# A change to a kernel

A Trainium2 kernel in raw Bass. Each change is traced through the code before it is run; then its result is given, and at the end why.

## The kernel

This version passes the check below. Parts that the changes do not touch are left out, as marked.

~~~python
from contextlib import ExitStack
import math
import concourse.bass as bass
from concourse import mybir
F32 = mybir.dt.float32
F32R = mybir.dt.float32r
BF16 = mybir.dt.bfloat16
U16 = mybir.dt.uint16
I16 = mybir.dt.int16
I32 = mybir.dt.int32
ACT = mybir.ActivationFunctionType
ALU = mybir.AluOpType
AX = mybir.AxisListType
P = 128
B, T, C = 8, 512, 256
KC = C // P
TJ = T // P
NF = 64
SHIFTS = [1 << s for s in range(9)]
TURN = 2.0 * math.pi
SIN_SCALE = 6.2831850
MAGIC = 1.5 * 2.0 ** 23
DCD, NEXP, H, NKEYS, KPH = 1024, 1024, 4, 64, 8
FC = DCD // P
NHI = NEXP // NKEYS
ROWS = 96
LQ = NKEYS // NHI
CANDS = 2 * KPH + 2 * (KPH - 2)
PICKED_ABOVE = 16.3
HEADS, FEAT = 16, 16
HEAD_ROWS = 32
LN_EPS = 1e-5
BIAS = {}
_at = 0
for _name, _n in (("v", C), ("z", C), ("proj", C), ("bd", C), ("f", P), ("gq", P), ("gz", P), ("id", P)):
    BIAS[_name] = (_at, _at + _n)
    _at += _n
NBIAS = _at
NGIVEN = BIAS["f"][1]
START = 1
class Named:
    pass
class ScanSignals:
    def __init__(self, sem, tag):
        self.all = [sem(f"{tag}_{n}") for n in (
            "stats_ready mv_ready var_eps rstd_ready xn_ready xT_psum xT_ready z_psum v_ready gs_ready "
            "f_psum whole_ready turns_ready wave_ready peak_ready peak_eps scale_ready y_ready y_psum "
            "proj_psum x_added "
        ).split()]
        (self.stats_ready, self.mv_ready, self.var_eps, self.rstd_ready, self.xn_ready, self.xT_psum,
         self.xT_ready, self.z_psum, self.v_ready, self.gs_ready, self.f_psum, self.whole_ready,
         self.turns_ready, self.wave_ready, self.peak_ready, self.peak_eps, self.scale_ready, self.y_ready,
         self.y_psum, self.proj_psum, self.x_added) = self.all
class FfnSignals:
    def __init__(self, sem, tag):
# ... lines 56 to 67 stand in the diff
        self.all = [sem(f"{tag}_{n}") for n in (
            "stats_ready mv_ready var_eps rstd_ready xn_ready qk_psum qk_ready squared var_ready "
            "head_dev rms_step scaled filled act_read dve_read masked "
            "y_psum y_copied y_turned den_step y_ready "
        ).split()]
        (self.stats_ready, self.mv_ready, self.var_eps, self.rstd_ready, self.xn_ready, self.qk_psum,
         self.qk_ready, self.squared, self.var_ready, self.head_dev, self.rms_step, self.scaled,
         self.filled, self.act_read, self.dve_read, self.masked,
         self.y_psum, self.y_copied, self.y_turned, self.den_step,
         self.y_ready) = self.all
def spread(ap, axis, n):
    out = ap.unsqueeze(axis)
    shape = list(out.shape)
    shape[axis] = n
    return out.to_broadcast(shape)
def setup(nc, w, io, sem):
    with ExitStack() as ctx:
        def tmp(name, shape, dt=F32):
            return ctx.enter_context(nc.sbuf_tensor(name, shape, dt))
        bank = [ctx.enter_context(nc.psum_tensor(f"setup_bank{i}", [P, 512], F32)) for i in range(4)]
        scan_loaded, loaded = sem("scan_loaded"), sem("loaded")
        consts_set, signals_open = sem("consts_set"), sem("signals_open")
        ident_ready = sem("ident_ready")
        steps = sem("pool_steps")
        job_done, job_out = sem("job_done"), sem("job_out")
        rows_loaded, upper_made = sem("rows_loaded"), sem("upper_made")
        bias_cleared, bias_moved = sem("bias_cleared"), sem("bias_moved")
        features_cleared = sem("features_cleared")
        outw = tmp("outw", [P, C])
        freqw = tmp("freqw", [P, 4, NF])
        attnw = tmp("attnw", [P, KC, 2 * C])
        outwT = tmp("outwT", [P, KC, P])
        attnqT = tmp("attnqT", [P, KC, C])
        bq_col, bo_col, id_col = tmp("bq_col", [P, KC]), tmp("bo_col", [P, KC]), tmp("id_col", [P, KC])
        ffq = tmp("ffq", [P, KC, H, 2, NKEYS])
        ffqT = tmp("ffqT", [P, H, C])
        keys = tmp("keys_rows", [P, 2, P])
        keysT = tmp("keysT", [P, 2, P])
        de = tmp("de_rows", [P, FC, C])
        wrow = tmp("wrow", [P, 4, 2, C])
        brow = tmp("brow", [1, NBIAS])
        rest = tmp("rest", [1, NBIAS])
        parts = tmp("parts", [1, 3, NBIAS], BF16)
        fq_row = tmp("fq_row", [1, NF])
        bias_rows = [
            (brow[0:1, BIAS["v"][0]:BIAS["v"][1]], io.attn_b[C:2 * C].unsqueeze(0)),
            (brow[0:1, BIAS["z"][0]:BIAS["z"][1]], io.out_b.unsqueeze(0)),
            (brow[0:1, BIAS["proj"][0]:BIAS["proj"][1]], io.proj_b.unsqueeze(0)),
            (brow[0:1, BIAS["bd"][0]:BIAS["bd"][1]], io.bd.unsqueeze(0)),
            (fq_row[:], io.freq_b.unsqueeze(0)),
        ]
        scan_loads = [
            (outw[:], io.out_W), (freqw[:], io.freq_W.rearrange("(k p) n -> p k n", p=P)),
            (attnw[:], io.attn_W.rearrange("(k p) n -> p k n", p=P)),
# ... lines 122 to 135 left out
        for k in range(KC):
            for q in range(2):
                loads.append((ffq[:, k, :, q, :], io.ffn_Wq[k * P:(k + 1) * P, q * C:(q + 1) * C]
                              .rearrange("p (h n) -> p h n", h=H)))
# ... lines 140 to 165 left out
        for k in range(KC):
            turned(keys[:, k, :], keysT[:, k, :])
            for h in range(H):
                turned(ffq[:, k, h].rearrange("p q n -> p (q n)"), ffqT[:, h, k * P:(k + 1) * P])
        for q in range(2):
            for h in range(H):
                rows = slice(q * NKEYS, (q + 1) * NKEYS)
                for k in range(KC):
                    jobs.append(([(ffqT[rows, h, k * P:(k + 1) * P],
                                   keysT[rows, h // 2, (h % 2) * NKEYS:(h % 2 + 1) * NKEYS])],
                                 P, wsim[:, k, (q * H + h) * NKEYS:(q * H + h + 1) * NKEYS], 1.0))
        wsim_made = len(jobs)
        deT_made = []
        for k in range(KC):
            for e in range(FC):
# ... lines 181 to 193 left out
        with nc.Block() as block:
            @block.sync
            def _(sp):
# ... lines 197 to 215 left out
                for y in range(2):
                    for a in range(8):
                        sp.dma_start(w.ue[16 * a:16 * a + 16, y:FC:2, :], ue[y, a]).then_inc(w.ue_loaded, 16)
# ... lines 219 to 221 left out
            def _(pool):
# ... lines 223 to 247 left out
                for h in range(H):
# ... lines 249 to 256 left out
                pool.wait_ge(steps, 4 + 2 * H)
# ... lines 258 to 283 left out
            def _(act):
                for dst, src in loads:
                    act.dma_start(dst, src, allow_slow_non_contiguous=True).then_inc(loaded, 16)
                act.wait_ge(steps, 4 + 2 * H)
# ... lines 288 to 300 left out
            def _(dve):
# ... lines 302 to 315 left out
                dve.tensor_scalar(brow[0:1, f0 + NF:f0 + 2 * NF], fq_row[:], 1.0 / TURN, 0.25,
                                  ALU.mult, ALU.add).then_inc(chain, 1)
# ... lines 318 to 345 left out
    S = w.scan_signals
# ... lines 347 to 354 left out
def scan_deviations(pool, w, r):
    S, rstd = w.scan_signals, w.scan_rstd
    for l in range(2):
        pool.wait_ge(S.mv_ready, r * (2 * TJ) + (l + 1) * TJ + START)
        pool.wait_ge(S.xn_ready, r * (2 * TJ) + START)
        pool.tensor_tensor(rstd[l][:], w.scan_mv[l][:, :, 1], w.eps[:, 0:TJ], ALU.add).then_inc(S.var_eps, 1)
# ... lines 361 to 363 left out
    S = w.scan_signals
# ... lines 365 to 377 left out
def ffn_deviations(pool, w, S, r):
    pool.wait_ge(S.xn_ready, r * TJ + START)
    pool.wait_ge(S.mv_ready, r * TJ + TJ + START)
    pool.tensor_tensor(w.rstd[:], w.mv[:, :, 1], w.eps[:, 0:TJ], ALU.add).then_inc(S.var_eps, 1)
# ... lines 382 to 393 left out
    S = w.attn_signals
# ... lines 395 to 400 left out
def attn_deviations(pool, w, r):
    S = w.attn_signals
    pool.wait_ge(S.xn_ready, r * TJ + START)
    pool.wait_ge(S.mv_ready, r * TJ + TJ + START)
    pool.tensor_tensor(w.rstd[:], w.mv[:, :, 1], w.eps[:, 0:TJ], ALU.add).then_inc(S.var_eps, 1)
    pool.wait_ge(S.var_eps, r + 1 + START)
    pool.tensor_tensor(w.rstd[:], w.rstd[:], w.minus_half[:, 0:TJ], ALU.pow).then_inc(S.rstd_ready, 1)
def attn_normalise(dve, w, r):
    S = w.attn_signals
# ... lines 410 to 413 left out
def scan_attention(nc, w, sem):
    with ExitStack() as ctx:
        def tmp(name, shape, dt=F32):
            return [ctx.enter_context(nc.sbuf_tensor(f"{name}{lane}", shape, dt)) for lane in range(2)]
# ... lines 418 to 425 left out
        whole, turns, wave = tmp("a_whole", [P, T]), tmp("a_turns", [P, T]), tmp("a_wave", [P, T])
        idle = tmp("a_idle", [P, 1])
        peak, scale = tmp("a_peak", [P, TJ]), tmp("a_scale", [P, TJ, 2])
        S = w.scan_signals
# ... lines 430 to 435 left out
        with nc.Block() as block:
            @block.vector
            def _(dve):
                for b in range(2, B):
                    dve.wait_ge(w.x_loaded[b], 16)
                def a_round(i, last):
# ... lines 442 to 444 left out
                    for s in range(NS):
# ... lines 446 to 449 left out
                        for l in range(2):
# ... lines 451 to 456 left out
                            dve.tensor_scalar(peak[l][:], peak[l][:], 1e-6, None, ALU.add).then_inc(S.peak_eps, 1)
# ... lines 458 to 469 left out
                        if last and s == 2:
                            ffn_moments(dve, w, w.ffn_signals["f1"], 0, range(0, 2))
                            ffn_moments(dve, w, w.ffn_signals["f1"], 0, range(2, 4))
# ... lines 473 to 476 left out
                    for l in range(2):
                        dve.wait_ge(S.proj_psum, nth(i, 1, 0, l) + START)
                        xs = w.x[:, bass.ds((i * 2 + l) * TJ, TJ), :].rearrange("p j c -> p (j c)")
                        dve.tensor_tensor(xs, zb[l][:], xs, ALU.add).then_inc(S.x_added, 1)
# ... lines 481 to 484 left out
            def _(pool):
# ... lines 486 to 496 left out
                ffn_deviations(pool, w, w.ffn_signals["f1"], 0)
            @block.tensor
            def _(pe):
# ... lines 500 to 519 left out
                with pe.Fori(0, ROUNDS) as i:
                    for l in range(2):
                        pe.wait_ge(S.xn_ready, i * (2 * TJ) + (l + 1) * TJ + START)
                        pe.wait_ge(S.x_added, i * 2 + START)
# ... lines 524 to 544 left out
                            mm.then_inc(S.f_psum, 1)
                            if l == 0 and s > 0:
                                for _ in range(3):
                                    pe.matmul(zb[l][:, 0:T], w.identb[:], spread(w.selb[:].rearrange("r h a l -> r (h a l)"), 1, 2),
                                              start=True, stop=True)
                                token_biases(l, "z", "gz" if more else None)
                        for l in range(2):
                            if s == 0:
                                pe.wait_ge(S.v_ready, nth(i, 1, 0, l) + START)
                            if l == 1 or s == 0:
                                token_biases(l, "z", "gz" if more else None)
                            pe.wait_ge(S.wave_ready, nth(i, NS, s, l) + START)
                            tokens(l, [wave[l]], [w.wz[:]], [w.gz[:]] if more else None, S.z_psum)
                    for l in range(2):
                        pe.wait_ge(S.y_ready, i * (2 * TJ) + (l + 1) * TJ + START)
                        turn_to(l, y[l], zb[l]).then_inc(S.y_psum, 1)
                    for l in range(2):
                        pe.wait_ge(S.xT_ready, nth(i, 2, 1, l) + START)
                        token_biases(l, "proj", None)
                        tokens(l, [xT[l][:, k, :] for k in range(KC)], [w.wproj[:, k, :] for k in range(KC)],
                               None, None).then_inc(S.proj_psum, 1)
            @block.scalar
            def _(act):
                with act.Fori(0, ROUNDS) as i:
                    act.activation(idle[0][:], w.eps[:, 0:1], ACT.Sin)
                    for l in range(2):
                        act.wait_ge(S.xT_psum, nth(i, 1, 0, l) + START)
                        act.activation(xT[l][:].rearrange("p k t -> p (k t)"), zb[l][:], ACT.Copy).then_inc(S.xT_ready, 1)
                    for l in range(2):
                        act.wait_ge(S.z_psum, halves(i, 0, l, 1) + START)
                        act.activation(v[l][:].rearrange("p j c -> p (j c)"), zb[l][:], ACT.Copy).then_inc(S.v_ready, 1)
                    for s in range(NS):
                        for l in range(2):
                            act.wait_ge(S.f_psum, nth(i, NS, s, l) + START)
                            act.activation(whole[l][:], fb[l][:], ACT.Copy, bias=MAGIC).then_inc(S.whole_ready, 1)
                        for l in range(2):
                            act.wait_ge(S.turns_ready, nth(i, NS, s, l) + START)
                            act.activation(wave[l][:], turns[l][:], ACT.Sin, scale=-SIN_SCALE).then_inc(S.wave_ready, 1)
                    for l in range(2):
                        act.wait_ge(S.y_psum, nth(i, 1, 0, l) + START)
                        act.activation(xT[l][:].rearrange("p k t -> p (k t)"), zb[l][:], ACT.Copy).then_inc(S.xT_ready, 1)
                ffn_normalise(act, w, w.ffn_signals["f1"], 0)
def experts_ffn(nc, w, io, sem, tag):
    with ExitStack() as ctx:
        def tmp(name, shape, dt=F32):
            return ctx.enter_context(nc.sbuf_tensor(f"{tag}_{name}", shape, dt))
        def psum(name, n):
            return ctx.enter_context(nc.psum_tensor(f"{tag}_{name}", [P, n], F32))
        G = TJ * H
        UNITS = 2 * FC
        TURN_X_IN = 4
        FIRST_OUT, RAMP_OUT, LATE_OUT = (0, 1), (4, 5), (6, 7, 2, 3)
        OUT_ORDER = FIRST_OUT + RAMP_OUT + LATE_OUT
# ... lines 598 to 604 stand in the diff
        hT = tmp("hT", [P, 2, KC, T], F32R)
        sim_row = tmp("sim", [P, TJ * 512])
        sim = sim_row[:].rearrange("p (t q h k) -> p t q h k", q=2, h=H, k=NKEYS)
        scoreT, digitsT = tmp("scoreT", [P, LQ, T]), tmp("digitsT", [P, LQ, T], BF16)
        digits = tmp("digits", [P, LQ, TJ, H, 2 * NHI], BF16)
        over_cols = tmp("over_cols", [P, TJ, 32])
        mixed = [mid[:, 0, :], mid[:, 1, :]]
        gated_at = [mid[:, f, :] for f in range(4)] + [E[:, 0, n, :] for n in range(2)] + mixed
        pairs = [gate[:], mid[:, 2:4, :]]
        hot_y = [E[:, 0, 2 * n:2 * n + 2].rearrange("p h t -> p (h t)").bitcast(BF16).rearrange(
            "p (h k j) -> p h k j", h=H, j=KPH) for n in range(2)]
        scores = scoreT[:].rearrange("p q (t h r) -> p q t h r", h=H, r=2 * NHI)
        ranking = digitsT[:].rearrange("p q t -> p (q t)").bitcast(F32).rearrange("p (n g i) -> p n g i", g=G, i=KPH)
        top, below, expo = ranking[:, 0:2], ranking[:, 2:4], ranking[:, 4:6]
        idx = tmp("idx", [P, 2, G, KPH], U16)
        spare = E[:, 1].rearrange("p h t -> p (h t)")
        half_codes = spare[:, 0:512].rearrange("p (h k n) -> p h k n", h=H, n=2)
        cand, marked, weight = (spare[:, 512 * n:512 * n + G * CANDS].rearrange("p (g c) -> p g c", g=G)
                                for n in (1, 2, 3))
        best, row_sum, beyond = ranking[:, 6], ranking[:, 7], tmp("beyond", [P, G, KPH])[:]
        count_code = tmp("count_code", [P, G, KPH], I16)
        total, ln_total, inv_total, offset, over, highest_sum = (tmp(n, [P, G]) for n in (
            "total", "ln_total", "inv_total", "offset", "over", "highest_sum"))
        idle, pause = tmp("idle", [P, 2]), tmp("pause", [P, 16])
        S = w.ffn_signals[tag]
        ROUNDS = B
        RANK_STEPS = 44
        readers = {"x": "both", "m": "act", "r": "act", "g": "both", "d": "both", "s": "act", "z": "dve",
                   "o": "dve", "S": "act", "R": "dve"}
        prepare = [("x", 0), ("m", 0), ("m", 1)]
        dense = [("g", 0), ("r", 0), ("r", 1), ("g", 1), ("r", 2), ("r", 3)] + [("g", f) for f in range(2, FC)]
        sparse = [("d", 0), ("s", 0), ("z", 0)] + [(n, 2 * c + p) for c in range(FC) for n in "SR" for p in range(2)]
        sparse.insert(len(sparse) - 1, ("o", 0))
        order = dense + sparse
        after = order.index(("R", 2 * TURN_X_IN + 1)) + 1
        each = order[:after] + prepare[:1] + order[after:] + prepare[1:]
        assert len(each) % 3 == 0
        steady = Turns(each, readers, prepare, each, S)
        final = Turns(order, readers, prepare, each, S)
        start = Turns(prepare, readers, [], [], S)
        def wide(turns, name):
            return two[turns.place(name)]
        def rects(x):
            return (x[:, :, 0:2 * KPH].rearrange("p g (i j) -> p g i j", j=KPH),
                    x[:, :, 2 * KPH:CANDS].rearrange("p g (i j) -> p g i j", j=2))
        with nc.Block() as block:
            @block.sync
            def _(sp):
                if tag == "f2":
                    for b in range(B):
                        sp.wait_ge(S.x_added, b + 1 + START)
                        sp.dma_start(io.out[b].rearrange("(j p) c -> p j c", p=P),
                                     w.x[:, b * TJ:(b + 1) * TJ, :]).then_inc(w.out_stored, 16)
                    sp.wait_ge(w.out_stored, 16 * B)
            @block.vector
            def _(dve):
# ... lines 661 to 666 left out
                def add_x(r):
                    dve.wait_ge(S.mix_used, r * FC + FC + START)
                    xs = w.x[:, bass.ds(r * TJ, TJ), :].rearrange("p j c -> p (j c)")
                    dve.tensor_tensor(xs, acc[:], xs, ALU.add).then_inc(S.x_added, 1)
                def a_round(i, turns, first, last):
# ... lines 672 to 680 left out
                    def highest(t):
# ... lines 682 to 686 left out
                        for q in range(2):
                            for h in range(H):
                                m = dve.max(top[:, q, t * H + h, :], sim[:, t, q, h, :])
                        link(("top", t), m)
                    def places(t):
                        need(("top", t))
                        carry_wait()
                        for q in range(2):
                            for h in range(H):
                                m = dve.max_index(idx[:, q, t * H + h, :], top[:, q, t * H + h, :], sim[:, t, q, h, :])
                        link(("idx", t), m)
                    def one_hot(t):
# ... lines 699 to 701 left out
                        lo = idx[:, 1, t * H:(t + 1) * H, ::-1]
                        link(("hot", t), dve.tensor_tensor(hot_y[t % 2], spread(w.iota_lo[:], 1, H),
                                                           spread(lo, 2, NKEYS), ALU.is_equal))
                    def half_code(t):
# ... lines 706 to 709 left out
                        link(("half", t), dve.scalar_tensor_tensor(
                            out=half_codes, in0=words[:, :, :, 2:4], scalar=2.0 ** 64, in1=words[:, :, :, 0:2],
                            op0=ALU.mult, op1=ALU.add))
                    def rank_code(t):
                        need(("half", t))
                        for h in range(H):
                            lo = half_codes[:, h].rearrange("p (q l) n -> p q l n", l=NHI)
                            m = dve.scalar_tensor_tensor(out=digits[:, :, t, h, NHI:], in0=lo[:, :, :, 1],
                                                         scalar=2.0 ** 32, in1=lo[:, :, :, 0], op0=ALU.mult, op1=ALU.add)
                        link(("code", t), m)
                    def gated(f):
                        dve.wait_ge(*turns.act_has_read(i, ("g", f)))
                        if f >= 6:
                            dve.wait_ge(S.mid_used, i * FC + OUT_ORDER.index(f - 6) + 1 + START)
                        dve.scalar_tensor_tensor(out=gated_at[f], in0=wide(turns, ("g", f))[:, T:2 * T],
                                                 scalar=w.bu[:, f:f + 1], in1=gate[:, f % 2, :],
                                                 op0=ALU.add, op1=ALU.mult).then_inc(S.dve_read, 1)
# ... lines 727 to 741 left out
                    link("highest_sum", dve.tensor_tensor(highest_sum[:], top[:, 0, :, 0], top[:, 1, :, 0], ALU.add))
                    half_code(TJ - 1)
                    for rect, xs, ys in zip(rects(cand), (top[:, 0, :, 0:2], top[:, 0, :, 2:KPH]),
                                            (top[:, 1], top[:, 1, :, 0:2])):
                        n, m = xs.shape[-1], ys.shape[-1]
                        link(("cand", m), dve.tensor_tensor(rect, spread(xs, 3, m), spread(ys, 2, n), ALU.add))
# ... lines 748 to 769 left out
                    with nc.allow_low_precision(reason="whole multiples of 2048 up to 16384"):
                        for rect, rows in zip(rects(cand), (slice(0, 2), slice(2, KPH))):
                            link(("count", rows.start), dve.tensor_reduce(count_code[:, :, rows], rect, AX.X, ALU.add))
                    need(("weight", 2))
                    for rect, rows in zip(rects(weight), (slice(0, 2), slice(2, KPH))):
                        link(("sum", rows.start), dve.tensor_reduce(row_sum[:, :, rows], rect, AX.X, ALU.add))
                    need(("sum", 2))
                    link("rows", dve.tensor_tensor(row_sum, row_sum, expo[:, 0], ALU.mult))
                    need(("count", 2))
                    link("hot_count", dve.tensor_tensor(hot_x, hot_x, spread(count_code[:].bitcast(BF16), 2, NHI), ALU.mult))
                    need("rows")
                    dve.tensor_reduce(total[:], row_sum, AX.X, ALU.add).then_inc(S.total_ready, 1)
                    gated(5)
                    link("beyond", dve.scalar_tensor_tensor(out=beyond, in0=idx[:, 0], scalar=float(NHI), in1=row_sum,
                                                            op0=ALU.is_ge, op1=ALU.mult))
                    need("hot_count")
                    link("four", dve.tensor_tensor(hot_x[:, :, :, 0:4], hot_x[:, :, :, 0:4], hot_x[:, :, :, 4:8], ALU.add))
                    dve.wait_ge(S.total_ready, i + 1 + START)
                    link("inv", dve.reciprocal(inv_total[:], total[:]))
                    need("four")
                    link("two", dve.tensor_tensor(hot_x[:, :, :, 0:2], hot_x[:, :, :, 0:2], hot_x[:, :, :, 2:4], ALU.add))
                    link("over", dve.tensor_reduce(over[:], beyond, AX.X, ALU.add))
                    need("two")
                    of_all = digits[:].rearrange("p q t h r -> p q (t h) r")[:, :, :, 0:NHI]
                    link("hi", dve.tensor_tensor(of_all[:, 0].unsqueeze(3), hot_x[:, :, :, 0:1], hot_x[:, :, :, 1:2], ALU.add))
                    need("over")
                    link("share", dve.tensor_tensor(over[:], over[:], inv_total[:], ALU.mult))
                    need("hi")
                    dve.tensor_copy(of_all[:, 1:LQ], spread(of_all[:, 0], 1, LQ - 1)).then_inc(S.digits_ready, 1)
                    gated(6)
                    need("share")
                    link("over_col", dve.tensor_reduce(over_cols[:, :, 31], over[:].rearrange("p (t h) -> p t h", h=H),
                                                       AX.X, ALU.add))
                    dve.wait_ge(S.ln_ready, i + 1 + START)
                    link("offset", dve.tensor_tensor(offset[:], highest_sum[:], ln_total[:], ALU.add))
                    need("offset")
                    shifted = scores[:].rearrange("p q t h r -> p q (t h) r")[:, :, :, 0:NHI]
                    hi = sim[:, :, 0, :, 0:NHI]
                    for part in (range(0, 1), range(1, LQ)):
                        for q in part:
                            m = dve.tensor_tensor(shifted[:, q].rearrange("p (t h) r -> p t h r", h=H), hi,
                                                  spread(offset[:].rearrange("p (t h) -> p t h", h=H), 3, NHI), ALU.subtract)
                        m.then_inc(S.shifted, 1)
                    gated(7)
                    assert len(steps) == RANK_STEPS, steps
                    dve.wait_ge(*turns.filled(i, ("d", 0)))
                    codes = wide(turns, ("d", 0))[:].bitcast(I16).rearrange("p (q t) -> p q t", t=T)
                    dve.tensor_scalar(digitsT[:, 2:4, :], codes[:, 2:4, :], 1.0 / 2048, None, ALU.mult
                                      ).then_inc(S.dve_read, 1)
                    dve.wait_ge(*turns.filled(i, ("z", 0)))
                    dve.tensor_copy(scoreT[:, 2:4, :].rearrange("p q t -> p (q t)"), wide(turns, ("z", 0))[:]
                                    ).then_inc(S.dve_read, 1)
                    if not last:
                        ffn_moments(dve, w, S, i + 1, range(0, 2))
                        ffn_moments(dve, w, S, i + 1, range(2, 4))
                    elif tag == "f1":
# ... lines 826 to 832 stand in the diff
                        else:
                            dve.wait_ge(S.mid_used, i * FC + OUT_ORDER.index(6 + c) + 1 + START)
                        dve.wait_ge(S.mix_step, i * FC + c + 1 + START)
# ... lines 836 to 859 stand in the diff
                        if not last and u == 2 * TURN_X_IN + 1:
                            rest_of_hT(i, turns)
                        if last and tag == "f1" and u == 2 * TURN_X_IN + 1:
                            attn_normalise(dve, w, 0)
                    add_heads(FC - 1)
                    mix(FC - 1)
                rest_of_hT(0, start)
                a_round(0, steady, first=True, last=False)
                with dve.Fori(1, ROUNDS - 1) as i:
                    a_round(i, steady, first=False, last=False)
                a_round(ROUNDS - 1, final, first=False, last=True)
                add_x(ROUNDS - 1)
# ... lines 872 to 885 stand in the diff
                    for wait in turns.free(i, name):
                        pe.wait_ge(*wait)
                    return wide(turns, name)
                def three_products(out, lhsT, rhs):
                    terms = [(k, a, b) for k in range(KC) for a, b in ((0, 0), (0, 1), (1, 0))]
                    for n, (k, a, b) in enumerate(terms):
                        mm = pe.matmul(out, lhsT(a, k), rhs(b, k), start=(n == 0), stop=(n == len(terms) - 1))
                    return mm
                def turn_x(i, turns, r):
                    pe.wait_ge(S.xn_ready, r * TJ + TJ + START)
                    out = claim(i, turns, ("x", 0))
                    for k in range(KC):
                        for j in range(TJ):
                            mm = pe.transpose(out[:, k * T + j * P:k * T + (j + 1) * P],
                                              xn[:, j, k * P:(k + 1) * P], w.ident[:])
                    mm.then_inc(S.filled, 1)
                def similarities(i, turns, n):
                    if n == 0:
                        for wait in turns.all_read(i, ("x", 0)):
                            pe.wait_ge(*wait)
                    out = claim(i, turns, ("m", n))
                    for t in (2 * n, 2 * n + 1):
                        mm = three_products(out[:, (t % 2) * 512:(t % 2 + 1) * 512],
                                            lambda a, k: hT[:, a, k, t * P:(t + 1) * P], lambda a, k: w.wsim[:, a, k, :])
                        mm.then_inc(S.filled if t % 2 else S.sim_half, 1)
                def a_round(i, turns, last):
                    def reaches(n):
                        out = claim(i, turns, ("r", n))
                        for c in (2 * n, 2 * n + 1):
                            mm = three_products(out[:, (c % 2) * T:(c % 2 + 1) * T],
                                                lambda a, k: w.deT[:, a, k, c * P:(c + 1) * P],
                                                lambda a, k: hT[:, a, k, :])
                        mm.then_inc(S.filled, 1)
                    def gates(f):
                        out = claim(i, turns, ("g", f))
                        for n, weights in enumerate((w.wg, w.wu)):
                            mm = three_products(out[:, n * T:(n + 1) * T], lambda a, k: weights[:, a, k, f * P:(f + 1) * P],
                                                lambda a, k: hT[:, a, k, :])
                        mm.then_inc(S.filled, 1)
                    def mlp_out(f):
                        pe.wait_ge(*turns.dve_has_read(i, ("g", f)))
                        for j in range(TJ):
                            mm = pe.matmul(acc[:, j * C:(j + 1) * C], gated_at[f][:, j * P:(j + 1) * P], w.wd[:, f, :],
                                           start=False, stop=True, skip_group_check=True)
                        mm.then_inc(S.mid_used, 1)
                    gates(0)
                    reaches(0)
                    reaches(1)
                    gates(1)
                    reaches(2)
                    reaches(3)
                    pe.wait_ge(S.x_added, i + START)
                    for n in range(2):
                        add_bias(pe, w, acc[:, n * 512:(n + 1) * 512], "bd", n, 2)
                    for f in range(2, FC):
# ... lines 941 to 944 left out
                    pe.wait_ge(S.digits_ready, i + 1 + START)
# ... lines 946 to 951 left out
                    for q in range(LQ):
                        if q == 0:
                            pe.wait_ge(S.lo_scores, i * TJ + TJ + START)
                        if q < 2:
                            pe.wait_ge(S.shifted, i * 2 + q + 1 + START)
# ... lines 957 to 964 left out
                    def experts(c):
                        pe.wait_ge(S.mix_ready, i * FC + c + 1 + START)
# ... lines 967 to 969 left out
                        mm.then_inc(S.mix_used, 1)
# ... lines 971 to 982 left out
                    for c in range(FC):
                        if c == FC // 2:
                            pe.wait_ge(*turns.dve_has_read(i, ("z", 0)))
                        for p in range(2):
                            fill(("S", 2 * c + p), w.sel, scoreT)
                        fill(("R", 2 * c), w.selb, digitsT)
# ... lines 989 to 992 left out
                        if c == FC - 1:
# ... lines 994 to 998 left out
                        fill(("R", 2 * c + 1), w.selb, digitsT)
# ... lines 1000 to 1003 left out
                        if c == FC - 1 and not last:
# ... lines 1005 to 1009 left out
                    experts(FC - 2)
                    experts(FC - 1)
# ... lines 1012 to 1019 left out
            def _(act):
                def upper_of_hT(i, turns):
                    act.wait_ge(*turns.filled(i, ("x", 0)))
                    act.activation(hT[:, 0].rearrange("p k t -> p (k t)"), wide(turns, ("x", 0))[:], ACT.Copy
                                   ).then_inc(S.act_read, 1)
                def copy_sims(i, turns, r):
                    act.activation(idle[:, 0:1], w.eps[:, 0:1], ACT.Silu)
                    for t in range(TJ):
                        name = ("m", t // 2)
                        if t % 2 == 0:
                            act.wait_ge(S.sim_half, r * 2 + t // 2 + 1 + START)
                        else:
                            act.wait_ge(*turns.filled(i, name))
                        act.activation(sim_row[:, t * 512:(t + 1) * 512],
                                       wide(turns, name)[:, t % 2 * 512:(t % 2 + 1) * 512], ACT.Copy
                                       ).then_inc(S.act_read if t % 2 else S.sim_first, 1)
                def lower_scores(i, t):
                    if t % 2 == 0:
                        act.wait_ge(S.sim_first, i * 2 + t // 2 + 1 + START)
                    else:
                        act.wait_ge(*steady.act_has_read(i - 1, ("m", t // 2)))
                    act.activation(scores[:, :, t, :, NHI:].rearrange("p q h l -> p h q l"),
                                   sim[:, t, 1].rearrange("p h (q l) -> p h q l", l=NHI), ACT.Copy
                                   ).then_inc(S.lo_scores, 1)
                def a_round(i, turns, last):
                    act.wait_ge(S.mix_ready, i * FC + START)
                    def reaches(n):
                        act.wait_ge(*turns.filled(i, ("r", n)))
                        act.activation(reach[:, 2 * n:2 * n + 2, :].rearrange("p c t -> p (c t)"),
                                       wide(turns, ("r", n))[:], ACT.Silu).then_inc(S.act_read, 1)
                    def gates(f):
                        act.wait_ge(*turns.filled(i, ("g", f)))
                        if f >= 2:
                            act.wait_ge(*turns.dve_has_read(i, ("g", f - 2)))
                        act.activation(gate[:, f % 2, :], wide(turns, ("g", f))[:, 0:T], ACT.Silu, bias=w.bg[:, f:f + 1]
                                       ).then_inc(S.act_read, 1)
                    for f in range(4):
                        gates(f)
                        lower_scores(i, f)
                        if f < 2:
                            reaches(2 * f)
                            reaches(2 * f + 1)
                    act.wait_ge(S.below_ready, i + 1 + START)
                    act.activation(expo, below, ACT.Exp).then_inc(S.expo_ready, 1)
                    for f in range(4, 7):
                        gates(f)
                    act.wait_ge(S.total_ready, i + 1 + START)
                    act.activation(ln_total[:], total[:], ACT.Ln, scale=1.0 / 2048).then_inc(S.ln_ready, 1)
                    gates(7)
                    act.activation(idle[:, 1:2], w.eps[:, 0:1], ACT.Exp)
                    act.wait_ge(*turns.filled(i, ("d", 0)))
                    codes = wide(turns, ("d", 0))[:].bitcast(I16).rearrange("p (q t) -> p q t", t=T)
                    act.activation(digitsT[:, 0:2, :], codes[:, 0:2, :], ACT.Copy, scale=1.0 / 2048
                                   ).then_inc(S.act_read, 1)
                    act.wait_ge(*turns.filled(i, ("s", 0)))
                    act.activation(scoreT[:, 0:2, :].rearrange("p q t -> p (q t)"), wide(turns, ("s", 0))[:], ACT.Copy
                                   ).then_inc(S.act_read, 1)
# ... lines 1077 to 1085 stand in the diff
                        if u == 2 * TURN_X_IN + 1 and not last:
                            upper_of_hT(i, turns)
                    if not last:
                        copy_sims(i, turns, i + 1)
                upper_of_hT(0, start)
                copy_sims(0, start, 0)
                with act.Fori(0, ROUNDS - 1) as i:
                    a_round(i, steady, last=False)
                a_round(ROUNDS - 1, final, last=True)
class Turns:
    def __init__(self, order, readers, before, each, S):
        self.order, self.reader = order, readers
        self.before, self.each = before, each
        self.S = S
    def _count(self, names, engine):
        return len([n for n in names if self.reader[n[0]] in (engine, "both")])
    def place(self, name):
        return (len(self.before) + self.order.index(name)) % 3
    def filled(self, i, name):
        return self.S.filled, i * len(self.each) + len(self.before) + self.order.index(name) + 1 + START
    def read(self, i, name):
        [wait] = self._read_to(i, self.order.index(name))
        return wait
    def act_has_read(self, i, name):
        return self._read_to(i, self.order.index(name))[0]
    def dve_has_read(self, i, name):
        return self._read_to(i, self.order.index(name))[-1]
    def act_read_past(self, i):
        return self.S.act_read, i * self._count(self.each, "act") + self._count(self.before, "act") + START
    def all_read(self, i, name):
        return self._read_to(i, self.order.index(name))
    def _read_to(self, i, at):
        waits = []
        past = self.each if self.each else self.order
        reader = self.reader[(self.order if at >= 0 else past)[at][0]]
        for engine, signal in (("act", self.S.act_read), ("dve", self.S.dve_read)):
            if reader in (engine, "both"):
                extra = (self._count(self.order[:at + 1], engine) if at >= 0
                         else -self._count(past[len(past) + at + 1:], engine))
                waits.append((signal, i * self._count(self.each, engine) + self._count(self.before, engine)
                              + extra + START))
        return waits
    def free(self, i, name):
        at = self.order.index(name) - 3
        return [] if at < 0 and not self.before else self._read_to(i, at)
def linear_attention(nc, w, sem):
    with ExitStack() as ctx:
        def tmp(name, shape, dt=F32):
            return ctx.enter_context(nc.sbuf_tensor(f"b_{name}", shape, dt))
        def psum(name, n):
            return ctx.enter_context(nc.psum_tensor(f"b_{name}", [P, n], F32))
        QH = 4
        GROUPS = HEADS // QH
        UNITS = 3 * GROUPS
# ... lines 1140 to 1159 left out
        S = w.attn_signals
# ... lines 1161 to 1178 left out
        with nc.Block() as block:
            @block.vector
            def _(dve):
                def variance(r, t):
                    dve.wait_ge(S.squared, r * TJ + t + 1 + START)
                    dve.tensor_reduce(var[:, t * NG:(t + 1) * NG], squares[:, t % 2], AX.X, ALU.add
                                      ).then_inc(S.var_ready, 1)
                def head_deviations(r, p):
# ... lines 1187 to 1190 left out
                    dve.tensor_scalar(v, v, LN_EPS, None, ALU.add).then_inc(S.rms_step, 1)
# ... lines 1192 to 1197 left out
                    dve.scalar_tensor_tensor(out=y, in0=z, scalar=1.5, in1=y, op0=ALU.add, op1=ALU.mult
# ... lines 1199 to 1211 left out
                def divide(i, g):
                    dve.wait_ge(S.y_turned, i * GROUPS + g + 1 + START)
                    y = aux[:].rearrange("p (t h f) -> p t h f", t=TJ, f=VW)
                    dve.tensor_scalar(den[:], y[:, :, :, FEAT], 1e-5, None, ALU.add).then_inc(S.den_step, 1)
# ... lines 1216 to 1221 left out
                def add_x(i, turns, n, r):
                    dve.wait_ge(*turns.filled(i, ("p", n)))
                    xs = w.x[:, bass.ds(r * TJ, TJ), :].rearrange("p j c -> p (j c)")
                    dve.tensor_tensor(xs, wide(turns, ("p", n))[:], xs, ALU.add).then_inc(S.dve_read, 1)
# ... lines 1226 to 1259 left out
                dve.tensor_reduce(mean[:], rows, AX.X, ALU.add).then_inc(centred, 1)
                dve.wait_ge(centred, 1)
                dve.scalar_tensor_tensor(out=rows, in0=spread(mean[:], 3, FEAT), scalar=-1.0 / FEAT, in1=rows,
                                         op0=ALU.mult, op1=ALU.add).then_inc(centred, 1)
# ... lines 1264 to 1278 left out
            def _(pool):
                pool.memset(qk_rows[:, :, :, FEAT:HEAD_ROWS], 0.0).then_inc(padded, 1)
                pool.memset(va[:], 1.0).then_inc(consts, 1)
                with pool.Fori(1, B) as r:
                    attn_deviations(pool, w, r)
# ... lines 1284 to 1474 left out
def program(nc, io, phases=("a", "f1", "b", "f2")):
    with ExitStack() as ctx:
# ... lines 1477 to 1488 left out
        w.wd, w.ue = sb("wd", [P, FC, C]), sb("ue", [P, FC, C])
        w.deT, w.wsim = sb("deT", [P, 2, KC, NEXP], F32R), sb("wsim", [P, 2, KC, 2 * H * NKEYS], F32R)
        w.wg, w.wu = sb("wg", [P, 2, KC, DCD], F32R), sb("wu", [P, 2, KC, DCD], F32R)
        w.bg, w.bu = sb("bg", [P, FC]), sb("bu", [P, FC])
# ... lines 1493 to 1497 left out
        w.ffn_signals = {"f1": FfnSignals(sem, "f1"), "f2": FfnSignals(sem, "f2")}
        w.all_signals = (w.scan_signals.all + w.attn_signals.all + w.ffn_signals["f1"].all
# ... lines 1500 to 1516 left out
        if "f1" in phases:
            experts_ffn(nc, w, io, sem, "f1")
# ... lines 1519 to 1570 left out
~~~

## The check

Each version is built for the chip and then run in the instruction-level simulator with its race detector on. The run must end, and the outputs must be finite and agree with the reference within bounds. A version can fail by a data race, a semaphore race, a deadlock, NaN or inf, wrong values, a read of memory that it has not written, or a refusal by the build. The simulator fills memory that was never written with NaN and refuses most reads of bytes that still belong to an earlier tile.

## Change 1, to the kernel above

~~~diff
--- before.py
+++ after.py
@@ -56,12 +56,12 @@
         self.all = [sem(f"{tag}_{n}") for n in (
             "stats_ready mv_ready var_eps rstd_ready shift_step shift_ready xn_ready filled act_read "
             "dve_read sim_half sim_first rank_step below_ready expo_ready total_ready ln_ready digits_ready "
-            "lo_scores shifted heads_added mix_step mix_ready mix_used mid_used x_added "
+            "lo_scores shifted heads_added late_added mix_step mix_ready mix_used mid_used x_added "
         ).split()]
         (self.stats_ready, self.mv_ready, self.var_eps, self.rstd_ready, self.shift_step,
          self.shift_ready, self.xn_ready, self.filled, self.act_read, self.dve_read, self.sim_half,
          self.sim_first, self.rank_step, self.below_ready, self.expo_ready, self.total_ready,
-         self.ln_ready, self.digits_ready, self.lo_scores, self.shifted, self.heads_added, self.mix_step,
+         self.ln_ready, self.digits_ready, self.lo_scores, self.shifted, self.heads_added, self.late_added, self.mix_step,
          self.mix_ready, self.mix_used, self.mid_used, self.x_added) = self.all
 class AttnSignals:
     def __init__(self, sem, tag):
@@ -598,7 +598,9 @@
         two, acc = [psum(f"two{n}", 1024) for n in range(3)], psum("acc", TJ * C)
         xn = w.xn
         hot_x = xn[:].rearrange("p j c -> p (j c)").bitcast(BF16).rearrange("p (g r i) -> p g r i", g=G, i=KPH)
-        E = tmp("E", [P, 2, H, T])
+        E, E_third = tmp("E", [P, 2, H, T]), tmp("E_third", [P, H, T])
+        chunk_E = [E[:, 0], E[:, 1], E_third[:]]
+        POOL_SUMS = FC - 2
         mid = tmp("mid", [P, 4, T])
         gate = tmp("gate", [P, 2, T])
         reach = tmp("reach", [P, FC, T])
@@ -826,7 +828,10 @@
                         attn_moments(dve, w, 0)
                     def mix(c):
                         both = pairs[c % 2]
-                        dve.wait_ge(S.heads_added, i * FC + c + 1 + START)
+                        if c < POOL_SUMS:
+                            dve.wait_ge(S.heads_added, i * POOL_SUMS + c + 1 + START)
+                        else:
+                            dve.wait_ge(S.late_added, i * (FC - POOL_SUMS) + c - POOL_SUMS + 1 + START)
                         dve.tensor_tensor(both[:, 0, :], both[:, 0, :], both[:, 1, :], ALU.add).then_inc(S.mix_step, 1)
                         if c >= 2:
                             dve.wait_ge(S.mix_used, i * FC + c - 1 + START)
@@ -836,24 +841,22 @@
                         dve.tensor_tensor(mixed[c % 2], both[:, 0, :], reach[:, c, :], ALU.mult).then_inc(S.mix_ready, 1)
                     def add_heads(c):
                         dve.wait_ge(*turns.dve_has_read(i, ("R", 2 * c + 1)))
-                        if c == 1:
-                            dve.wait_ge(S.mid_used, i * FC + FC + START)
-                        dve.tensor_tensor(pairs[c % 2], E[:, c % 2, 0:2], E[:, c % 2, 2:4], ALU.add
-                                          ).then_inc(S.heads_added, 1)
+                        dve.tensor_tensor(pairs[c % 2], chunk_E[c % 3][:, 0:2], chunk_E[c % 3][:, 2:4], ALU.add
+                                          ).then_inc(S.late_added, 1)
                     for u in range(UNITS):
                         c, p = u // 2, u % 2
-                        two_heads = E[:, c % 2, 2 * p:2 * p + 2].rearrange("p h t -> p (h t)")
+                        two_heads = chunk_E[c % 3][:, 2 * p:2 * p + 2].rearrange("p h t -> p (h t)")
                         dve.wait_ge(*turns.act_has_read(i, ("S", u)))
                         dve.wait_ge(*turns.filled(i, ("R", u)))
                         dve.scalar_tensor_tensor(out=two_heads, in0=wide(turns, ("R", u))[:], scalar=PICKED_ABOVE,
                                                  in1=two_heads, op0=ALU.is_gt, op1=ALU.mult).then_inc(S.dve_read, 1)
                         if u == UNITS - 2:
-                            last_rows = E[96:P, c % 2, 0]
+                            last_rows = chunk_E[c % 3][96:P, 0]
                             dve.wait_ge(*turns.filled(i, ("o", 0)))
                             dve.wait_ge(*turns.dve_has_read(i, ("R", u)))
                             dve.tensor_tensor(last_rows, wide(turns, ("o", 0))[96:P, 0:T], last_rows, ALU.add
                                               ).then_inc(S.dve_read, 1)
-                        if p == 0 and c >= 1:
+                        if p == 0 and c > POOL_SUMS:
                             add_heads(c - 1)
                         if p == 1 and c >= 1:
                             mix(c - 1)
@@ -872,14 +875,21 @@
             @block.gpsimd
             def _(pool):
                 def a_round(i, turns, last):
-                    for c in range(FC):
-                        if c == 3 and not last:
+                    for c in range(POOL_SUMS):
+                        pool.wait_ge(*turns.dve_has_read(i, ("R", 2 * c + 1)))
+                        if c == 1:
+                            pool.wait_ge(S.mid_used, i * FC + FC + START)
+                        if c >= 2:
+                            pool.wait_ge(S.mix_ready, i * FC + c - 1 + START)
+                        pool.tensor_tensor(pairs[c % 2], chunk_E[c % 3][:, 0:2], chunk_E[c % 3][:, 2:4], ALU.add
+                                           ).then_inc(S.heads_added, 1)
+                        if c == 0 and not last:
                             ffn_deviations(pool, w, S, i + 1)
+                        if c == 0 and last and tag == "f1":
+                            attn_deviations(pool, w, 0)
                 with pool.Fori(0, ROUNDS - 1) as i:
                     a_round(i, steady, last=False)
                 a_round(ROUNDS - 1, final, last=True)
-                if tag == "f1":
-                    attn_deviations(pool, w, 0)
             @block.tensor
             def _(pe):
                 def claim(i, turns, name):
@@ -1077,9 +1087,9 @@
                     for u in range(UNITS):
                         c, p = u // 2, u % 2
                         act.wait_ge(*turns.filled(i, ("S", u)))
-                        if c >= 2 and p == 0:
-                            act.wait_ge(S.heads_added, i * FC + c - 1 + START)
-                        act.activation(E[:, c % 2, 2 * p:2 * p + 2].rearrange("p h t -> p (h t)"),
+                        if c >= 3 and p == 0:
+                            act.wait_ge(S.heads_added, i * POOL_SUMS + c - 2 + START)
+                        act.activation(chunk_E[c % 3][:, 2 * p:2 * p + 2].rearrange("p h t -> p (h t)"),
                                        wide(turns, ("S", u))[:], ACT.Exp).then_inc(S.act_read, 1)
                         if u == 2 * TURN_X_IN - 3 and not last:
                             ffn_normalise(act, w, S, i + 1)
~~~

### Trace

1. The hunks in order.
- `FfnSignals`: new name `late_added`, in the string and in the unpacking.
- Buffers: `E_third` [128, 4, 512] F32, 8 KiB per partition; `chunk_E` of three views; `POOL_SUMS = 6`.
- `mix`: waits `heads_added` for c < 6, `late_added` for c = 6, 7.
- `add_heads` (Vector): loses its `mid_used` wait, uses `chunk_E[c % 3]`, increments `late_added`; called only for c = 6 and 7. The unit loop uses `chunk_E`.
- Pool: sums heads for c = 0..5 into `pairs`, with the moved `mid_used` wait, a `mix_ready` wait, and the deviations after c = 0.
- Scalar: writes `chunk_E[c % 3]`; waits `heads_added` from c = 3.

2. Names and START. Both lists read "heads_added late_added mix_step", so the unpacking agrees. The new semaphore is in `self.all`, and `w.all_signals` is built from those lists, so it receives START the same way. Two semaphores are added. The printed class lists give 21 + 21 + 27 + 27 = 96, beside setup's and other single ones.

3. Counts. `heads_added` is raised 6 times a round by Pool, and waited on as `i * POOL_SUMS + c + 1 + START`. For i = 0 the waits are 2..7; for i = 3, 20..25; for i = 7, 44..49. `late_added` is raised twice a round: c = 6 waits i*2 + 2, c = 7 waits i*2 + 3. For i = 7 these are 16 and 17, and the total is START + 16 = 17. The test `p == 0 and c > POOL_SUMS` fires only at u = 14 and calls `add_heads(6)`; the trailing `add_heads(FC - 1)` gives 7. No chunk is summed twice or left out. Within the rounds each semaphore has one incrementing engine.

4. May Scalar overwrite a chunk that Pool still reads? Chunk c replaces c-3. At c = 3 the wait is i*6 + 1 + START, which is sum 0; at c = 5, sum 2; at c = 7, i*6 + 5 + START, sum 4. Each is exactly the earlier reader. Pool's own wait on `dve_has_read(i, ("R", 2 * c + 1))` carries Vector's in-place masking of that chunk, so the WAW with Vector closes too.

5. Chunks 0, 1, 2 of the next round have no such wait. At round start Scalar does `act.wait_ge(S.mix_ready, i * FC + START)`, so all eight mixes of the previous round have finished, and each mix waited for its sum. Sum 5, the last reader of `E_third`, and the Vector sums 6 (`E[:, 0]`) and 7 (`E[:, 1]`) are thereby behind it. In round 0 the first `E_third` access is Scalar's write at u = 4, before any read.

6. Other users of `E`: `hot_y`, `gated_at[4]` and `[5]` in `E[:, 0]`, and `spare` in `E[:, 1]`. Chunks 0 and 1 land there as before, at units 0 to 3. Could Vector's writes in round i+1 meet a Pool read of round i? Vector passed `mix(5)` and hence sum 5, so every Pool read is over. Chunks 6 and 7 fall on indices 0 and 1 again, so `last_rows` at u = 14 is `E[96:P, 1, 0]`, the same bytes as before.

7. `pairs[0]` is `gate`, now written by Pool at c = 0. Who still reads `gate`? `gated(7)` reads gate slot 1 and increments `dve_read`; R1 is later in that same ordered count, so Pool's wait covers it. `gated(7)` in turn waited for Scalar's activation of g7, the last writer. In the next round Scalar writes `gate` only after all mixes, among them `mix(6)`.

8. `pairs[1]` is `mid[:, 2:4]`, holding gated 2 and 3, which TensorE reads in the late outputs. Pool's `if c == 1: pool.wait_ge(S.mid_used, i * FC + FC + START)` covers all eight. For c = 2..5 Pool waits `mix_ready` i*8 + c - 1, which is `mix(c-2)`, the previous reader and in-place writer of the same pair. At c = 2 that is 1 + START, at c = 5 it is 4 + START, `mix(3)`. Both correct.

9. Did Vector lose anything with its own `mid_used` wait? `mix(0)` and `mix(1)` have their own waits: `OUT_ORDER.index(6 + c) + 1` gives 5 and 6, guarding `mid[:, 0]` and `mid[:, 1]`. Vector's `add_heads(7)` writes `pairs[1]` after `mix(5)`, which waited sum 5, which follows sum 1 and its wait. `add_heads(6)` writes `pairs[0]` after `mix(4)` was issued at u = 11; `mix` waits for its own `mix_step` internally, and the final product's read of the pair is covered by the wait of `add_heads(6)` for R13, which Vector issues after it, at u = 13. Later waits on `dve_has_read` cover R13, and for c = 7 R15, with "o" counted before it.

10. Deadlock? Vector at u = 3 runs `mix(0)`, needing sum 0, which needs R1 only: already behind. At u = 5 `mix(1)` needs sum 1: R3 and the late outputs. Formerly Vector blocked on those same outputs at u = 4, earlier, so TensorE cannot newly depend on Vector first. `mix(5)` at u = 13 needs sum 5, hence R11 and `mix(3)` (u = 9). Scalar at u = 6 needs sum 0, at u = 8 sum 1, at u = 14 sum 4 (R9 and `mix(2)` at u = 7). No wait points forward.

11. Deviations after sum 0. Scalar's `ffn_normalise` at u = 5 needs `rstd`; Pool needs only R1 and the moments, which Vector issues before the unit loop. `xn_ready` at (i+1)*TJ is the preceding normalisation, long past. For f1's last round `attn_deviations` waits on `attn_moments`, again before the loop, and `attn_normalise` on Vector at u = 9 comes after sum 0. Its write to `w.rstd` cannot meet round 7's feed-forward normalisation, since R1 of round 7 depends on that `xn`. The printed parts of both deviation functions hold; the rest of `ffn_deviations` is left out and unchanged.

12. Legality. Pool's operands are F32 SBUF of shape [128, 2, 512], output likewise; `pairs` and `chunk_E` hold no PSUM, which GpSimd cannot touch by the PSUM page of the Trainium skill. Pool reads no Pool-written bytes in these sums, so the no-barrier warning between Q7 cores does not apply.

13. Space. Printed persistent tensors include `wd` 8, `ue` 8, `deT` 16, `wsim` 8, `wg` and `wu` 32 KiB, with `x` probably 32 and `xn` 4; the phase's own come to roughly 87 KiB with the new 8. That is about 195 KiB against the roughly 208 usable on the SBUF page of the Trainium skill. The remaining weights are left out, so the total cannot be formed; a refusal stays possible.

14. Weighing. No data race, miscount or cycle is found. The riskiest new access is Pool's write into `pairs[1]` beside TensorE's late reads, closed by the `mid_used` wait at c = 1; next is the reuse of a chunk, closed by `i * POOL_SUMS + c - 2 + START`. The unseen space total is the main doubt. The forecast is a pass.

Verdict before the run: it passes the check (chance of passing: 83 in 100).

### Result

The version passed the check. It also gave the right result on a Trainium2 chip.

## Why change 1 passed

A near version deadlocked:

~~~text
DeadlockException: Deadlock detected!
simulate(): machine quiescent with 45 timeline(s) still parked — deadlock:
  core 0 I-3513: parked on SemWait { wait: SyncWait { sync_type: semaphore, id: 124, ant_name: Some("b_rstd_ready"), wait_mode: sem_ge_imm, wait_value: Some(2), wait_reg: None }, receive_overhead_ns: 7 }
  core 0 I-3650: parked on SemWait { wait: SyncWait { sync_type: semaphore, id: 151, ant_name: Some("f1_dve_read"), wait_mode: sem_ge_imm, wait_value: Some(220), wait_reg: None }, receive_overhead_ns: 8 }
[cut]
~~~

From that version to this one:

~~~diff
--- before.py
+++ after.py
@@ -886,9 +886,9 @@
                         if c == 0 and not last:
                             ffn_deviations(pool, w, S, i + 1)
+                        if c == 0 and last and tag == "f1":
+                            attn_deviations(pool, w, 0)
                 with pool.Fori(0, ROUNDS - 1) as i:
                     a_round(i, steady, last=False)
                 a_round(ROUNDS - 1, final, last=True)
-                if tag == "f1":
-                    attn_deviations(pool, w, 0)
             @block.tensor
             def _(pe):
~~~

The easiest place to break is the last round of f1, where Pool now has two duties: head sums and the attention layer's `rstd`. At u = 2 * TURN_X_IN + 1 = 9, Vector runs `attn_normalise(dve, w, 0)` inside its unit loop. By the near version's message, an instruction waits for `b_rstd_ready` to reach 2, which Pool raises in `attn_deviations`.

In the near version `attn_deviations` stood after Pool's `a_round`, hence after sum 5. Sum 5 waits for `turns.dve_has_read(i, ("R", 11))`. Recounted: 7 rounds of 28 Vector reads, plus 1 from prepare, plus 8 g, d, z and R0 to R11 (22), plus START, gives 220. That is the parked `f1_dve_read` value. Vector issues R11 only at u = 11, after the normalisation, so each side waited for the other; I-3650 is likely Pool's sum 5 and I-3513 likely Vector's normalisation.

In this version `if c == 0 and last and tag == "f1":` runs the deviations after sum 0, which needs only R1, issued at u = 1. The rule comes from the code: each engine meets its waits in its own program order. Two other new waits, `i * POOL_SUMS + c - 2 + START` and `i * FC + c - 1 + START`, name the previous user of each buffer. This version also gave the right result on a chip.

The trace in hindsight. Step 11 decided it: `attn_deviations` follows sum 0, which needs only R1, while `attn_normalise` comes at u = 9. It did not say what a later place would cost, but its order is the one the near version's deadlock confirms. Recounted: 96 semaphores by the class lists, `heads_added` waits 44..49 and `late_added` 16 and 17 in round 7, `OUT_ORDER` waits 5 and 6. Step 11 leaned partly on bodies left out, and step 13 on an unprinted total and a guessed size for `x`. The result settles that the allocation fits.

To carry over. When work moves to an engine that also supplies another engine's later input, find that input's wait in the consumer's loop and check that every earlier wait of the supplier needs only consumer steps before it. Here Pool's deviations had to precede sum 5, which needs R11.
